# A change to a kernel

A Trainium2 kernel in raw Bass for eight cores. Each change is traced through the code before it is run; then its result is given, and at the end why.

## The inputs

From the reference program:

~~~python
kernel_name = 'mk_seq_postln_d1_jaxref_1024_49daa0'
def setup_inputs(seed: int = 0):
    np.random.seed(seed)
    _w = jnp.asarray
    def _L0_attn_setup():
        import jax, jax.numpy as jnp
        import numpy as np
        HEADS = 16
        EPS = 1e-06
        key = jax.random.key(seed)
        k0, k1, k2, k3, k4 = jax.random.split(key, 5)
        b, t, dim = (2, 2048, 1024)
        scale = 0.02
        return {'hidden_states': jax.random.normal(k0, (b, t, dim), dtype=jnp.float32), 'Wq': jax.random.normal(k1, (dim, dim), dtype=jnp.float32) * scale, 'Wk': jax.random.normal(k2, (dim, dim), dtype=jnp.float32) * scale, 'Wv': jax.random.normal(k3, (dim, dim), dtype=jnp.float32) * scale, 'Wo': jax.random.normal(k4, (dim, dim), dtype=jnp.float32) * scale}
    _L0_attn_in = _L0_attn_setup()
    def _L0_ffn_setup():
        import jax, jax.numpy as jnp
        import numpy as np
        B, S, IN, OUT = (4, 8192, 1024, 1024)
        EPS = 1e-06
        def _xla_quantized_matmul(x2d, weight_q, weight_scale):
            amax = jnp.max(jnp.abs(x2d), axis=-1, keepdims=True)
            x_scale = jnp.maximum(amax, EPS) / 127.0
            x_q = jnp.clip(jnp.round(x2d / x_scale), -128, 127).astype(jnp.int8)
            acc = jax.lax.dot_general(x_q, weight_q, (((1,), (1,)), ((), ())), preferred_element_type=jnp.int32)
            return acc.astype(jnp.float32) * x_scale * weight_scale[None, :]
        key = jax.random.key(seed)
        k1, k2, k3, k4 = jax.random.split(key, 4)
        x = jax.random.normal(k1, (B, S, IN), dtype=jnp.float32)
        weight_q = jax.random.randint(k2, (OUT, IN), -128, 128, dtype=jnp.int32).astype(jnp.int8)
        weight_scale = jax.random.uniform(k3, (OUT,), dtype=jnp.float32, minval=0.001, maxval=0.01)
        bias = jax.random.normal(k4, (OUT,), dtype=jnp.float32) * 0.01
        return {'x': x, 'weight_q': weight_q, 'weight_scale': weight_scale, 'bias': bias}
    _L0_ffn_in = _L0_ffn_setup()
    _d = {
        "L0_attn_hidden_states": _L0_attn_in["hidden_states"],
        "L0_attn_Wq": _L0_attn_in["Wq"],
        "L0_attn_Wk": _L0_attn_in["Wk"],
        "L0_attn_Wv": _L0_attn_in["Wv"],
        "L0_attn_Wo": _L0_attn_in["Wo"],
        "L0_ffn_weight_q": _L0_ffn_in["weight_q"],
        "L0_ffn_weight_scale": _L0_ffn_in["weight_scale"],
        "L0_ffn_bias": _L0_ffn_in["bias"],
    }
    _x0 = _d["L0_attn_hidden_states"]
    _d["L0_attn_hidden_states"] = jax.random.normal(jax.random.fold_in(jax.random.key(seed), 1), (8, 2048, 1024), dtype=_x0.dtype)
    del _x0
    return _d
~~~

## The kernel

This version passes the check below. Lines that stand in the diff are not repeated here, as marked.

~~~python
import contextlib
import numpy as np
import concourse.bass as bass
import concourse.mybir as mybir
from concourse.bass_utils import run_bass_kernel_spmd
F32 = mybir.dt.float32
F16 = mybir.dt.float16
I8 = mybir.dt.int8
AF = mybir.ActivationFunctionType
ALU = mybir.AluOpType
AX = mybir.AxisListType
NCORES = 8
T = 2048
D = 1024
H = 16
NT = T // 128
NCH = D // 128
NP = H // 2
QC = T // 512
RSQRT2 = 0.7071067811865476
QSCALE = 0.125
EPS_Z = 1e-6
EPS_LN = 1e-5
HMAGIC = 1536.0
# ... lines 25 to 31 stand in the diff
VB = 130
VROW = NP * VB
SUM_DOWN = 2.0 ** -11
class Sem:
    def __init__(self, handle, name):
        self.h = handle
        self.n = 0
        self.name = name
class Prog:
    ENGINES = ("sync", "gpsimd", "tensor", "scalar", "vector")
    def __init__(self, nc, stack):
        self.nc = nc
        self.stack = stack
        self.q = {e: [] for e in self.ENGINES}
        self.passed = {}
        self.done = {e: self.sem("done_" + e) for e in ("gpsimd", "tensor", "scalar", "vector")}
    def sem(self, name):
        return Sem(self.stack.enter_context(self.nc.semaphore(name)), name)
    def _queue(self, eng, fn, waits, sem, k):
        todo = []
        for tok in waits:
            if tok is None:
                continue
            s, v = tok
            key = (eng, s.name)
            if v <= 0 or self.passed.get(key, 0) >= v:
                continue
            self.passed[key] = v
            todo.append((s, v))
        self.q[eng].append((todo, fn, sem, k))
    def op(self, eng, fn, waits=(), inc=True):
        s = self.done[eng]
        self._queue(eng, fn, waits, s if inc else None, 1)
        if inc:
            s.n += 1
        return (s, s.n)
    def dma(self, eng, fn, sem, waits=()):
        self._queue(eng, fn, waits, sem, 16)
        sem.n += 16
        return (sem, sem.n)
    def emit(self):
        def play(eng, todo):
            for waits, fn, sem, k in todo:
                for s, v in waits:
                    eng.wait_ge(s.h, v)
                inst = fn(eng)
                if sem is not None:
                    inst.then_inc(sem.h, k)
        with self.nc.Block() as block:
            for name in self.ENGINES:
                todo = self.q[name]
                if not todo:
                    continue
                getattr(block, name)(lambda eng, todo=todo: play(eng, todo))
def build_nc():
    nc = bass.Bass("TRN2", target_bir_lowering=False,
                   dynamic_dma_scratch_size=4096)
    d_xtok = nc.dram_tensor("x_tok", [T, D], F32, kind="ExternalInput").ap()
    d_xT = nc.dram_tensor("xT", [QC, 128, NCH * 512], F32, kind="ExternalInput").ap()
    d_wq = nc.dram_tensor("wq", [NP, 128, D], F32, kind="ExternalInput").ap()
    d_wk = nc.dram_tensor("wk", [NP, 128, D], F32, kind="ExternalInput").ap()
    d_wv = nc.dram_tensor("wv", [2, 128, NCH * 512], F32, kind="ExternalInput").ap()
    d_wo = nc.dram_tensor("wo", [2, 128, NCH * 512], F32, kind="ExternalInput").ap()
    d_wf = nc.dram_tensor("wf", [2, 128, NCH * 512], I8, kind="ExternalInput").ap()
    d_wsb = nc.dram_tensor("wsb", [128, D], F32, kind="ExternalInput").ap()
# ... lines 97 to 103 stand in the diff
    def sb(name, cols, dt, at=None, parts=128):
        size = cols * {F32: 4, F16: 2, I8: 1}[dt]
        if at is None:
            at = place[0]
            place[0] += (size + 31) // 32 * 32
        return nc.alloc_sbuf_tensor_at(name, [parts, cols], dt, offset=at)
    kT = sb("kT", NP * T, F16)
    vx = sb("vx", NT * VROW, F16)
    qT = sb("qT", QRING * 512, F16)
    slot = [sb(f"slot{i}", NCH * 512, F16) for i in range(3)]
    wr = sb("wr", WRING * D, F16)
    wv = sb("wv_sb", 2 * NCH * 512, F16)
    wo = sb("wo_sb", 2 * NCH * 512, F16)
# ... lines 117 to 124 stand in the diff
    biasb = sb("biasb_sb", D, F32)
# ... lines 126 to 133 stand in the diff
    sel, fold, step = cst[:, 384:576], cst[:, 576:704], cst[:, 704:1216]
    x_slot = [1, 0, 2, 1]
    o_slot = [1, 0, 2, 0]
    assert place[0] <= nc.sbuf_usable_end, place[0]
    c_rs = consts[:, 0:1]
    c_eps = consts[:, 1:2]
    def st(i):
        return lambda a, b: stat[:, i * NT + a: i * NT + b]
    (S1a, S1b, SQ, MX, MN, M1, V1, MSQ, XS, RQ, S2, MM2, D1, S2a, S2b, SQ2) = [
        st(i) for i in range(16)]
    ps = [ctx.enter_context(nc.psum_tensor(f"ps{i}", [128, 1024], F32)) for i in range(2)]
    oab = ctx.enter_context(nc.psum_tensor("oab", [128, 1024], F32))
    fb = [ctx.enter_context(nc.psum_tensor(f"fb{i}", [128, 512], F32)) for i in range(2)]
    sem_c = {}
    tok_c = {}
    def load_c(name, dst, src):
        sem_c[name] = P.sem("c_" + name)
        tok_c[name] = P.dma("sync", lambda e: e.dma_start(dst[:, :], src), sem_c[name])
    load_c("cst", cst, d_cst)
    P.op("vector", lambda e: e.memset(consts[:, 0:1], RSQRT2), inc=False)
    P.op("vector", lambda e: e.memset(consts[:, 1:2], EPS_LN), inc=False)
    vx_ones = vx[:, :].rearrange("p (b g) -> p b g", g=VB)[:, :, 64:66]
    t_const = P.op("vector", lambda e: e.memset(vx_ones, 1.0))
    tok_x = {}
    def xs(c, fi, a=0, b=512):
        return slot[x_slot[c]][:, fi * 512 + a: fi * 512 + b]
    def load_x(c, pieces, waits=()):
        w = NCH // pieces
        for i in range(pieces):
            s = P.sem(f"x{c}_{i}")
            a, b = i * w * 512, (i + 1) * w * 512
            t = P.dma("gpsimd", lambda e, c=c, a=a, b=b: e.dma_start(
                slot[x_slot[c]][:, a:b], d_xT[c, :, a:b]), s, waits)
            for fi in range(i * w, (i + 1) * w):
                tok_x[(c, fi)] = t
    tok_w = {}
    ring_order = [(c, w, j) for c in range(QC) for w in ("wk", "wq") for j in range(NP)]
    ring_place = {key: i % WRING for i, key in enumerate(ring_order)}
    ring_used = {}
    ring_next = [0]
    sem_ring = [P.sem(f"ring{i}") for i in range(WRING)]
    def load_ring():
        i = ring_next[0]
        if i >= len(ring_order):
            return
        before = None
        if i >= WRING:
            before = ring_used.get(ring_order[i - WRING])
            if before is None:
                return
        ring_next[0] += 1
        c, w, j = ring_order[i]
        src = (d_wk if w == "wk" else d_wq)[j]
        k = i % WRING
        tok_w[ring_order[i]] = P.dma("gpsimd", lambda e: e.dma_start(
            wr[:, k * D:(k + 1) * D], src), sem_ring[k], [before])
    def load_w2(name, dst, src, half, pieces, waits=()):
        w = NCH // pieces
        for i in range(pieces):
            s = P.sem(f"{name}{half}_{i}")
            a, b = i * w * 512, (i + 1) * w * 512
            t = P.dma("gpsimd", lambda e, a=a, b=b: e.dma_start(
                dst[:, half * NCH * 512 + a: half * NCH * 512 + b], src[half, :, a:b]), s, waits)
            for fi in range(i * w, (i + 1) * w):
                tok_w[(name, half, fi)] = t
    load_ring()
    load_x(0, 4)
    for j in range(WRING - 1):
        load_ring()
    bank = {"n": 0, "free": [None, None]}
# ... lines 204 to 209 stand in the diff
        for i, (lhs, rhs, w) in enumerate(pairs):
            tok = P.op("tensor", lambda e, lhs=lhs, rhs=rhs, i=i: e.matmul(
                out, lhs, rhs, start=(i == 0), stop=(i == n - 1)),
                list(w) + (list(waits) if i == 0 else []), inc=(i == n - 1))
            if i == n - 1:
                box.append(tok)
            if i % per == per - 1:
                yield per
    evac_q = {}
    evac_k = {}
    evac_v = {}
    t_slast = {}
    t_xdone = {}
    def proj_qk(c, p, which):
        if which == "wq" and c * NP + p >= QRING:
            while t_slast.get(c * NP + p - QRING) is None:
                yield 0
        bk, bi, free = take()
        r = ring_place[(c, which, p)]
        pairs = []
        for fi in range(NCH):
            pairs.append((wr[:, r * D + fi * 128: r * D + (fi + 1) * 128], xs(c, fi),
                          [tok_x[(c, fi)], tok_w[(c, which, p)]]))
        box = []
        yield from mm8(bk[:, :], pairs, [free], box)
        ring_used[(c, which, p)] = box[0]
        t_xdone[c] = box[0]
        load_ring()
        if which == "wk":
            dst = kT[:, p * T + c * 512: p * T + (c + 1) * 512]
            tok = P.op("vector", lambda e: e.tensor_copy(dst, bk[:, :]), [box[0]])
            evac_k[(c, p)] = tok
        else:
            s = (c * NP + p) % QRING
            dst = qT[:, s * 512:(s + 1) * 512]
            tok = P.op("vector", lambda e: e.tensor_scalar(dst, bk[:, :], QSCALE, None, ALU.mult),
                       [box[0], t_slast.get(c * NP + p - QRING)])
            evac_q[(c, p)] = tok
        bank["free"][bi] = tok
    def proj_v(c, tt, half):
        kt = c * 4 + tt
        bk, bi, free = take()
        pairs = []
        for fi in range(NCH):
            pairs.append((xs(c, fi, tt * 128, (tt + 1) * 128),
                          wv[:, (half * NCH + fi) * 512:(half * NCH + fi + 1) * 512],
                          [tok_x[(c, fi)], tok_w[("wv", half, fi)]]))
        box = []
        yield from mm8(bk[:, :], pairs, [free], box)
        t_xdone[c] = box[0]
        base = kt * VROW + half * 4 * VB
        dst = vx[:, base: base + 4 * VB].rearrange("p (q g) -> p q g", g=VB)
        src = bk[:, :].rearrange("p (q a d) -> p q a d", a=2, d=64)
        P.op("vector", lambda e: e.tensor_copy(dst[:, :, 0:64], src[:, :, 0, :]), [box[0]], inc=False)
        tok = P.op("vector", lambda e: e.tensor_copy(dst[:, :, 66:130], src[:, :, 1, :]))
        evac_v[(c, tt, half)] = tok
        bank["free"][bi] = tok
    t_bs = {}
    def block_sums(c):
        for a, b in ((0, 3 * VB), (3 * VB, 6 * VB), (6 * VB, 8 * VB)):
            bk, bi, free = take()
            waits = [free, tok_c["cst"], t_const] + [evac_v[(c, tt, half)] for tt in range(4)
                                                     for half in range(2)]
            for j in range(4):
                kt = 4 * c + j
                tok = P.op("tensor", lambda e, j=j, kt=kt, bk=bk, a=a, b=b: e.matmul(
                    bk[:, 0:b - a], sel[:, 63 - j:191 - j], vx[:, kt * VROW + a: kt * VROW + b],
                    start=(j == 0), stop=(j == 3 and c == 0)), waits, inc=(j == 3 and c == 0))
                waits = []
                if j % 2:
                    yield 2
            if c:
                tok = P.op("tensor", lambda e, bk=bk, a=a, b=b: e.matmul(
                    bk[:, 0:b - a], fold, bs[(c - 1) % 2][:, a:b], start=False, stop=True),
                    [t_bs[c - 1]])
            dst = bs[c % 2]
            t = P.op("vector", lambda e, bk=bk, a=a, b=b: e.tensor_copy(dst[:, a:b], bk[:, 0:b - a]),
                     [tok, t_oconst.get(c - 2)])
            t = P.op("vector", lambda e, bk=bk, a=a, b=b: e.tensor_tensor(
                dst[64:128, a:b], bk[64:128, 0:b - a], dst[64:128, a:b], ALU.subtract), [t])
# ... lines 290 to 312 stand in the diff
        out.append(([(4 * c, 0, 512, 0)], 512, 128))
        out.append(([(4 * c + 2, 256, 256, 0)], 256, 128))
        out.append(([(4 * c + 3, 384, 128, 0), (4 * c + 1, 128, 384, 128)], 512, 256))
        return out
    gu = [0]
    def attention(c):
        seq = []
        for p in range(NP):
            tiles = u_tiles(c)
            for i, (subs, cols, diag) in enumerate(tiles):
                seq.append((p, i, len(tiles), subs, cols, diag, gu[0]))
                gu[0] += 1
        def scores(p, i, n, subs, cols, diag, g):
            pt = ps[g % 2]
            s = (c * NP + p) % QRING
            waits = [t_sq.get(g - 2), evac_q[(c, p)]]
            for k, (kt, qo, w, col) in enumerate(subs):
                waits.append(evac_k[(kt // 4, p)])
                for ab in range(2):
                    r = ab * 64
                    last = ab == 1 and k == len(subs) - 1
                    tok = P.op("tensor", lambda e, r=r, kt=kt, qo=qo, w=w, col=col, ab=ab: e.matmul(
                        pt[:, ab * 512 + col: ab * 512 + col + w],
                        kT[r:r + 64, p * T + kt * 128: p * T + (kt + 1) * 128],
                        qT[r:r + 64, s * 512 + qo: s * 512 + qo + w],
                        start=True, stop=True, tile_position=(r, 0)), waits, inc=last)
                    waits = []
            t_s[g] = tok
            if i == n - 1:
                t_slast[c * NP + p] = tok
            u = ub[g % NU]
            src = pt[:, :].rearrange("p (a w) -> p a w", a=2)[:, :, 0:cols]
            dst = u[:, :].rearrange("p (a w) -> p a w", a=2)[:, :, 0:cols]
            tok = P.op("scalar", lambda e: e.activation(dst, src, AF.Square, bias=c_rs, scale=RSQRT2),
                       [t_s[g], t_o.get(g - NU), t_const])
# ... lines 348 to 366 stand in the diff
                    last = ab == 1 and k == len(subs) - 1
                    tok = P.op("tensor", lambda e, base=base, qo=qo, w=w, col=col, ab=ab, k=k: e.matmul(
                        oab[:, ab * 512 + qo: ab * 512 + qo + w],
                        vx[:, base: base + 128],
                        u[:, ab * 512 + col: ab * 512 + col + w],
                        start=False, stop=(i == n - 1 and k == len(subs) - 1)),
                        waits + [evac_v[(kt // 4, kt % 4, p // 4)]], inc=last)
                    waits = []
            t_o[g] = tok
# ... lines 376 to 389 stand in the diff
                t = P.op("vector", lambda e: e.tensor_scalar(
# ... lines 391 to 397 stand in the diff
                    rzb[b][64:128, :], d_z[b, 512:1024][None, :].broadcast_to([64, 512])), sem_zb[b])
                def norm():
# ... lines 400 to 407 stand in the diff
            if j >= LOOK:
                outputs(*seq[j - LOOK])
            yield 1
    sem_xl = [P.sem(f"xl{i}") for i in range(NX1)]
    sem_ou = [P.sem(f"ou{i}") for i in range(NX1)]
    t_xl = {}
    t_out = {}
    t_x1 = {}
    t_sq1 = {}
    t_chain = {}
    t_xq = {}
    t_xqT = {}
    t_tr = {}
    t_r2 = {}
    t_ff = {}
    t_mm2 = {}
    t_odone = {}
    t_xb = {}
    t_junk = [None]
    quant = [0]
    def load_tile(t):
# ... lines 429 to 438 stand in the diff
            for p in range(NP):
                pairs.append((slot[o_slot[c]][:, p * 512 + tt * 128: p * 512 + (tt + 1) * 128],
                              wo[:, (half * NCH + p) * 512:(half * NCH + p + 1) * 512],
                              [t_norm[c * NP + p], tok_w[("wo", half, p)]]))
            box = []
            yield from mm8(bk[:, :], pairs, [free], box)
            t_odone[c] = box[0]
            acc = (S1a if half == 0 else S1b)(t, t + 1)
            xh = x1[b][:, half * 512:(half + 1) * 512]
# ... lines 448 to 461 stand in the diff
        t = V(lambda e: e.tensor_tensor(M1(a, b), S1a(a, b), S1b(a, b), ALU.add), [t_chain[t0 + 1]])
        t = V(lambda e: e.tensor_scalar(M1(a, b), M1(a, b), INV1024, None, ALU.mult), [t])
# ... lines 464 to 483 stand in the diff
            return
        quant[0] += 2
        for k in (t0, t0 + 1):
            bf = k % NX1
            t_xq[k] = P.op("vector", lambda e, k=k, bf=bf: e.tensor_scalar(
                xq[k % 2][:, :], x1[bf][:, :], S2(k, k + 1), MM2(k, k + 1), ALU.mult, ALU.add),
# ... lines 490 to 495 stand in the diff
        for j in range(NCH):
            tok = P.op("tensor", lambda e, j=j: e.transpose(
                pt[:, j * 128:(j + 1) * 128], xq[t % 2][:, j * 128:(j + 1) * 128], ident),
                waits, inc=(j == NCH - 1))
            waits = []
            if j % 4 == 3:
# ... lines 502 to 516 stand in the diff
            pairs = []
            for fi in range(NCH):
                pairs.append((xqT[t % 2][:, fi * 128:(fi + 1) * 128],
                              wf[:, (half * NCH + fi) * 512:(half * NCH + fi + 1) * 512],
                              [te, tok_w[("wf", half, fi)]]))
            box = []
            yield from mm8(bk[:, :], pairs, [free], box)
            t_ff[t] = box[0]
            xh = x1[b][:, half * 512:(half + 1) * 512]
            t1 = P.op("vector", lambda e, bk=bk, half=half: e.scalar_tensor_tensor(
                bk[:, :], bk[:, :], XS(t, t + 1), wsb[:, half * 512:(half + 1) * 512],
                ALU.mult, ALU.mult), [box[0], tok_c["wsb"]])
            acc = (S2a if half == 0 else S2b)(t, t + 1)
            tok = P.op("vector", lambda e, bk=bk, xh=xh, acc=acc: e.scalar_tensor_tensor(
# ... lines 531 to 540 stand in the diff
        t = V(lambda e: e.tensor_tensor(M1(a, b), S2a(a, b), S2b(a, b), ALU.add), [t_r2[t0 + 1]])
        t = V(lambda e: e.tensor_scalar(M1(a, b), M1(a, b), INV1024, None, ALU.mult), [t])
# ... lines 543 to 572 stand in the diff
            if kind == "K":
                yield from proj_qk(c, i, "wk")
            elif kind == "Q":
                yield from proj_qk(c, i, "wq")
            elif kind == "V":
                yield from proj_v(c, i % 4, i // 4)
            elif kind == "S":
                yield from block_sums(c)
# ... lines 581 to 587 stand in the diff
                yield from post(c - 1, [it])
    def drive(main, steps, fill, total):
# ... lines 590 to 596 stand in the diff
                if w is None:
                    live = False
                elif w == 0:
                    given += 0.01
# ... lines 601 to 649 stand in the diff
    return nc
_NC_CACHE = None
def kernel(L0_attn_hidden_states, L0_attn_Wq, L0_attn_Wk, L0_attn_Wv,
           L0_attn_Wo, L0_ffn_weight_q, L0_ffn_weight_scale, L0_ffn_bias):
    global _NC_CACHE
    hs = np.asarray(L0_attn_hidden_states, dtype=np.float32)
    assert hs.shape == (NCORES, T, D)
    def by_pairs(w):
        w = np.asarray(w, np.float32).T.reshape(NCH, 128, NP, 128)
        return np.ascontiguousarray(w.transpose(2, 1, 0, 3)).reshape(NP, 128, D)
    def by_halves(w, dt):
        w = np.asarray(w, dt).T.reshape(NCH, 128, 2, 512)
        return np.ascontiguousarray(w.transpose(2, 1, 0, 3)).reshape(2, 128, NCH * 512)
    wsb = np.ascontiguousarray(np.broadcast_to(
        np.asarray(L0_ffn_weight_scale, np.float32)[None, :], (128, D)))
    biasb = np.ascontiguousarray(np.broadcast_to(
        np.asarray(L0_ffn_bias, np.float32)[None, :], (128, D)))
    tri = np.triu(np.ones((128, 128), np.float16))
    tri2 = np.ascontiguousarray(np.concatenate([tri, tri], axis=1))
    identm = np.eye(128, dtype=np.float16)
    sel = np.zeros((128, 192), np.float16)
    sel[:, 64] = SUM_DOWN
    sel[:, 128] = SUM_DOWN
    fold = np.zeros((128, 128), np.float16)
    step = np.zeros((128, 512), np.float16)
    for r in (0, 64):
        fold[r:r + 5, 0] = 1.0
        fold[r:r + 5, 64] = 1.0
        step[r, :] = 0.5 / SUM_DOWN
        for i in range(1, 4):
            step[r + i, 128 * i:] = 0.5 / SUM_DOWN
    cst = np.ascontiguousarray(np.concatenate([tri2, identm, sel, fold, step], axis=1))
    if _NC_CACHE is None:
        _NC_CACHE = build_nc()
    nc = _NC_CACHE
    shared = {
        "wq": by_pairs(L0_attn_Wq), "wk": by_pairs(L0_attn_Wk),
        "wv": by_halves(L0_attn_Wv, np.float32), "wo": by_halves(L0_attn_Wo, np.float32),
        "wf": by_halves(L0_ffn_weight_q, np.int8), "wsb": wsb, "biasb": biasb,
        "cst": cst,
    }
    in_maps = []
    for i in range(NCORES):
        xt = hs[i].T.reshape(NCH, 128, QC, 512).transpose(2, 1, 0, 3)
        in_maps.append({
            "x_tok": np.ascontiguousarray(hs[i]),
            "xT": np.ascontiguousarray(xt).reshape(QC, 128, NCH * 512),
            **shared,
        })
    res = run_bass_kernel_spmd(nc, in_maps, core_ids=list(range(NCORES)))
    out = np.stack([res.results[i]["out"] for i in range(NCORES)], axis=0)
    return out.astype(np.float32)
~~~

## The check

Each version is built for the chip and then run in the instruction-level simulator with its race detector on. The run must end, and the outputs must be finite and agree with the reference within bounds. A version can fail by a data race, a semaphore race, a deadlock, NaN or inf, wrong values, a read of memory that it has not written, or a refusal by the build. The simulator fills memory that was never written with NaN and refuses most reads of bytes that still belong to an earlier tile.

## Change 1, to the kernel above

~~~diff
--- before.py
+++ after.py
@@ -25,7 +25,10 @@
 INV1024 = 1.0 / 1024.0
 INV127 = 1.0 / 127.0
 NU = 4
-LOOK = 2
+LOOK = 3
+NB = 6
+STEP_US = 0.86
+SLOT_US = 0.215
 QRING = 8
 NX1 = 4
 WRING = 7
@@ -97,7 +100,7 @@
     d_biasb = nc.dram_tensor("biasb", [128, D], F32, kind="ExternalInput").ap()
     d_cst = nc.dram_tensor("cst", [128, 1216], F16, kind="ExternalInput").ap()
     d_out = nc.dram_tensor("out", [T, D], F32, kind="ExternalOutput").ap()
-    d_z = nc.dram_tensor("zscr", [2, 1024], F32, kind="Internal").ap()
+    d_z = nc.dram_tensor("zscr", [NB, 1024], F32, kind="Internal").ap()
     ctx = contextlib.ExitStack()
     P = Prog(nc, ctx)
     place = [4224]
@@ -117,8 +120,9 @@
     wf = sb("wf_sb", 2 * NCH * 512, F16)
     x1 = [sb(f"x1{i}", D, F32) for i in range(NX1)]
     ub = [sb(f"u{i}", 1024, F16) for i in range(NU)]
-    osb = [sb(f"osb{i}", 1024, F32) for i in range(2)]
+    osb = [sb(f"osb{i}", 1024, F32) for i in range(2)] + x1
     rzb = [sb(f"rzb{i}", 512, F32) for i in range(2)]
+    rzb += [sb(f"rzb{i + 2}", 512, F32, at=place[0] + 2048 * i) for i in range(4)]
     xq = [sb(f"xq{i}", D, F16) for i in range(2)]
     xqT = [sb(f"xqT{i}", D, F16) for i in range(2)]
     wsb = sb("wsb_sb", D, F32)
@@ -126,8 +130,8 @@
     bs = [sb(f"bs{i}", VROW, F16) for i in range(2)]
     cst = sb("cst_sb", 1216, F16)
     consts = sb("consts", 8, F32)
-    zg = [sb(f"zg{i}", 16, F32, parts=64) for i in range(2)]
-    rz = [sb(f"rz{i}", 16, F32, parts=64) for i in range(2)]
+    zg = [sb(f"zg{i}", 16, F32, parts=64) for i in range(NB)]
+    rz = [sb(f"rz{i}", 16, F32, parts=64) for i in range(NB)]
     stat = sb("stat", 16 * NT, F32)
     junk = sb("junk", D, I8)
     tri2, ident = cst[:, 0:256], cst[:, 256:384]
@@ -204,6 +208,7 @@
     def take():
         i = bank["n"] % 2
         bank["n"] += 1
+        run_until(lambda: not callable(bank["free"][i]))
         return fb[i], i, bank["free"][i]
     def mm8(out, pairs, waits, box, per=2):
         n = len(pairs)
@@ -290,23 +295,30 @@
             bank["free"][bi] = t
         t_bs[c] = t
     t_oconst = {}
-    clock = {"step": 0}
+    clock = {"now": 0.0, "n": 0}
     later = []
-    def at_step(n, fn):
-        later.append((clock["step"] + n, fn))
-    def run_later(force=False):
-        while later and (force or later[0][0] <= clock["step"]):
-            later.pop(0)[1]()
+    def at(delay, fn):
+        later.append((clock["now"] + delay, clock["n"], fn))
+        clock["n"] += 1
+        later.sort(key=lambda x: x[:2])
+    def run_later():
+        while later and later[0][0] <= clock["now"]:
+            later.pop(0)[2]()
+    def run_until(there):
+        while not there():
+            clock["now"] = max(clock["now"], later[0][0])
+            later.pop(0)[2]()
     t_u = {}
     t_sq = {}
     t_o = {}
     t_s = {}
-    t_oev = [None]
+    t_oev = [None, None]
+    t_buf = {}
     t_norm = {}
-    sem_zg = [P.sem(f"zg{i}") for i in range(2)]
-    sem_zs = [P.sem(f"zs{i}") for i in range(2)]
-    sem_zb = [P.sem(f"zb{i}") for i in range(2)]
-    sem_mv = [P.sem(f"mv{i}") for i in range(2)]
+    sem_zg = [P.sem(f"zg{i}") for i in range(NB)]
+    sem_zs = [P.sem(f"zs{i}") for i in range(NB)]
+    sem_zb = [P.sem(f"zb{i}") for i in range(NB)]
+    sem_mv = [P.sem(f"mv{i}") for i in range(NB)]
     t_ofree = {}
     def u_tiles(c):
         out = [([(kt, 0, 512, 0)], 512, 0) for kt in range(4 * c)]
@@ -348,19 +360,23 @@
             t_sq[g] = tok
             if diag:
                 ud = u[:, :].rearrange("p (a w) -> p a w", a=2)[:, :, 0:diag]
-                tok = P.op("vector", lambda e: e.scalar_tensor_tensor(
-                    ud, ud, 0.5, tri2[:, None, 0:diag].broadcast_to([128, 2, diag]),
-                    ALU.add, ALU.mult), [t_sq[g], tok_c["cst"]])
-            t_u[g] = tok
+                def mask():
+                    t_u[g] = P.op("vector", lambda e: e.scalar_tensor_tensor(
+                        ud, ud, 0.5, tri2[:, None, 0:diag].broadcast_to([128, 2, diag]),
+                        ALU.add, ALU.mult), [t_sq[g], tok_c["cst"]])
+                at(1.0, mask)
+            else:
+                t_u[g] = tok
         def outputs(p, i, n, subs, cols, diag, g):
             u = ub[g % NU]
+            run_until(lambda: g in t_u)
             waits = [t_u[g]]
             if i == 0:
                 for ab in range(2):
                     base = p * VB + ab * 2
                     t_oconst[c] = P.op("tensor", lambda e, ab=ab, base=base: e.matmul(
                         oab[:, ab * 512: ab * 512 + 512], bs[c % 2][:, base: base + 128], step,
-                        start=True, stop=False), [t_oev[0], t_bs[c], t_const])
+                        start=True, stop=False), [t_oev[ab], t_bs[c], t_const])
             for k, (kt, qo, w, col) in enumerate(subs):
                 for ab in range(2):
                     base = kt * VROW + p * VB + ab * 2
@@ -376,14 +392,20 @@
             if i == n - 1:
                 finish(c * NP + p, p, tok)
         def finish(k, p, tok):
-            b = k % 2
-            tok = P.op("scalar", lambda e: e.copy(osb[b][:, :], oab[:, :]),
-                       [tok, t_norm.get(k - 2)])
-            t_oev[0] = tok
+            b = k % (NB if c == 0 else 2)
+            before = t_buf.get(b)
+            if before:
+                run_until(lambda: before[0] in t_norm)
+                before = t_norm[before[0]]
+            t_buf[b] = (k,)
+            t_oev[0] = P.op("scalar", lambda e: e.copy(osb[b][:, 0:512], oab[:, 0:512]),
+                            [tok, before])
+            t_oev[1] = P.op("vector", lambda e: e.tensor_copy(osb[b][:, 512:1024], oab[:, 512:1024]),
+                            [tok, before])
             P.dma("sync", lambda e: e.dma_start(zg[b][0:32, :], osb[b][64:65, 0:512]),
-                  sem_zg[b], [tok, t_norm.get(k - 2)])
+                  sem_zg[b], [t_oev[0], before])
             tz = P.dma("sync", lambda e: e.dma_start(zg[b][32:64, :], osb[b][62:63, 512:1024]),
-                       sem_zg[b])
+                       sem_zg[b], [t_oev[1]])
             tm = P.dma("sync", lambda e: e.dma_start(
                 osb[b][64:128, 0:512], osb[b][64:128, 512:1024]), sem_mv[b], [tz])
             def invert():
@@ -391,7 +413,7 @@
                     zg[b][:, :], zg[b][:, :], EPS_Z, None, ALU.add), [tz])
                 t = P.op("vector", lambda e: e.reciprocal(rz[b][:, :], zg[b][:, :]), [t])
                 ts = P.dma("sync", lambda e: e.dma_start(d_z[b], rz[b][:, :]), sem_zs[b],
-                           [t, t_norm.get(k - 2)])
+                           [t, before])
                 P.dma("sync", lambda e: e.dma_start(
                     rzb[b][0:64, :], d_z[b, 0:512][None, :].broadcast_to([64, 512])), sem_zb[b], [ts])
                 tb = P.dma("sync", lambda e: e.dma_start(
@@ -400,8 +422,8 @@
                     t_norm[k] = P.op("vector", lambda e: e.tensor_tensor(
                         slot[o_slot[c]][:, p * 512:(p + 1) * 512], osb[b][:, 0:512], rzb[b][:, :],
                         ALU.mult), [tb, tm, t_ofree[c]])
-                at_step(4 if c else 3, norm)
-            at_step(4 if c else 2, invert)
+                at(10.0 if c == 0 else 7.0, norm)
+            at(10.0 if c == 0 else 5.5, invert)
         for j in range(len(seq) + LOOK):
             if j < len(seq):
                 scores(*seq[j])
@@ -429,10 +451,13 @@
         b = t % NX1
         t_xl[t] = P.dma("gpsimd", lambda e: e.dma_start(
             x1[b][:, :], d_xtok[t * 128:(t + 1) * 128, :]), sem_xl[b],
-            [t_out.get(t - NX1)])
+            [t_out.get(t - NX1), t_norm[t + 2] if t < NX1 else None])
     def out_proj(t):
         c, tt = t // 4, t % 4
         b = t % NX1
+        run_until(lambda: all(c * NP + p in t_norm for p in range(NP)))
+        if t not in t_xl:
+            load_tile(t)
         for half in range(2):
             bk, bi, free = take()
             pairs = []
@@ -448,14 +473,16 @@
             tok = P.op("vector", lambda e, bk=bk, xh=xh, acc=acc: e.scalar_tensor_tensor(
                 xh, bk[:, :], 1.0, xh, ALU.mult, ALU.add, accum_out=acc), [box[0], t_xl[t]])
             bank["free"][bi] = tok
-        t_x1[t] = tok
-        t_sq1[t] = P.op("scalar", lambda e: e.activation(
-            junk[:, :], x1[b][:, :], AF.Square, accum_out=SQ(t, t + 1)),
-            [tok, t_junk[0]])
-        t_junk[0] = t_sq1[t]
         P.op("vector", lambda e: e.reduce_max(MX(t, t + 1), x1[b][:, :], AX.X), [tok], inc=False)
-        t_mn = P.op("vector", lambda e: e.tensor_reduce(MN(t, t + 1), x1[b][:, :], AX.X, ALU.min))
-        t_chain[t] = t_mn
+        t_chain[t] = P.op("vector", lambda e: e.tensor_reduce(
+            MN(t, t + 1), x1[b][:, :], AX.X, ALU.min))
+        def square():
+            t_sq1[t] = P.op("scalar", lambda e: e.activation(
+                junk[:, :], x1[b][:, :], AF.Square, accum_out=SQ(t, t + 1)), [tok, t_junk[0]])
+            t_junk[0] = t_sq1[t]
+            if t % 2:
+                at(3.5, lambda: chain1(t - 1))
+        at(1.2, square)
     def chain1(t0):
         a, b = t0, t0 + 2
         V = lambda fn, w: P.op("vector", fn, w)
@@ -464,20 +491,25 @@
         t = V(lambda e: e.tensor_tensor(MSQ(a, b), M1(a, b), M1(a, b), ALU.mult), [t])
         t = V(lambda e: e.scalar_tensor_tensor(V1(a, b), SQ(a, b), INV1024, MSQ(a, b),
                                                ALU.mult, ALU.subtract), [t, t_sq1[t0 + 1]])
-        ts = P.op("scalar", lambda e: e.activation(V1(a, b), V1(a, b), AF.Sqrt, bias=c_eps), [t])
+        tv = t
         t = V(lambda e: e.tensor_tensor(MX(a, b), MX(a, b), M1(a, b), ALU.subtract), [])
         t = V(lambda e: e.tensor_tensor(D1(a, b), M1(a, b), MN(a, b), ALU.subtract), [t])
         t = V(lambda e: e.tensor_tensor(MX(a, b), MX(a, b), D1(a, b), ALU.max), [t])
-        yield 0
-        t = V(lambda e: e.reciprocal(V1(a, b), V1(a, b)), [ts, t])
-        t = V(lambda e: e.tensor_tensor(XS(a, b), MX(a, b), V1(a, b), ALU.mult), [t])
-        t = V(lambda e: e.tensor_scalar(XS(a, b), XS(a, b), 1e-6, INV127, ALU.max, ALU.mult), [t])
-        t = V(lambda e: e.reciprocal(RQ(a, b), XS(a, b)), [t])
-        t = V(lambda e: e.tensor_tensor(S2(a, b), V1(a, b), RQ(a, b), ALU.mult), [t])
-        t = V(lambda e: e.tensor_tensor(MM2(a, b), M1(a, b), S2(a, b), ALU.mult), [t])
-        t = V(lambda e: e.tensor_scalar(MM2(a, b), MM2(a, b), -1.0, HMAGIC, ALU.mult, ALU.add), [t])
-        t_mm2[t0] = t
-        quantize()
+        def root():
+            ts = P.op("scalar", lambda e: e.activation(
+                V1(a, b), V1(a, b), AF.Sqrt, bias=c_eps), [tv])
+            at(1.8, lambda: scales(ts, t))
+        def scales(ts, t):
+            t = V(lambda e: e.reciprocal(V1(a, b), V1(a, b)), [ts, t])
+            t = V(lambda e: e.tensor_tensor(XS(a, b), MX(a, b), V1(a, b), ALU.mult), [t])
+            t = V(lambda e: e.tensor_scalar(XS(a, b), XS(a, b), 1e-6, INV127, ALU.max, ALU.mult), [t])
+            t = V(lambda e: e.reciprocal(RQ(a, b), XS(a, b)), [t])
+            t = V(lambda e: e.tensor_tensor(S2(a, b), V1(a, b), RQ(a, b), ALU.mult), [t])
+            t = V(lambda e: e.tensor_tensor(MM2(a, b), M1(a, b), S2(a, b), ALU.mult), [t])
+            t_mm2[t0] = V(lambda e: e.tensor_scalar(
+                MM2(a, b), MM2(a, b), -1.0, HMAGIC, ALU.mult, ALU.add), [t])
+            quantize()
+        at(1.5, root)
     def quantize():
         t0 = quant[0]
         if t0 not in t_mm2 or (t0 > 0 and t0 - 1 not in t_tr):
@@ -490,6 +522,7 @@
                 [t_mm2[t0], t_tr.get(k - 2)])
     def turn(t):
         b = t % NX1
+        run_until(lambda: t in t_xq)
         bk, bi, free = take()
         pt = bk[:, :].bitcast(F16)
         waits = [free, t_xq[t], tok_c["cst"]]
@@ -502,15 +535,19 @@
                 yield 1
         t_tr[t] = tok
         quantize()
-        te = P.op("scalar", lambda e: e.activation(xqT[t % 2][:, :], pt, AF.Copy, bias=-HMAGIC),
-                  [tok, t_ff.get(t - 2)])
-        bank["free"][bi] = te
-        t_xqT[t] = te
+        before = t_ff.get(t - 2)
+        def back():
+            t_xqT[t] = P.op("scalar", lambda e: e.activation(xqT[t % 2][:, :], pt, AF.Copy, bias=-HMAGIC),
+                            [tok, before])
+            bank["free"][bi] = t_xqT[t]
+        bank["free"][bi] = back
+        at(0.5, back)
         t_xb[t] = P.op("vector", lambda e: e.scalar_tensor_tensor(
             x1[b][:, :], x1[b][:, :], V1(t, t + 1), biasb[:, :], ALU.mult, ALU.add),
             [t_xq[t], tok_c["biasb"]])
     def ffn(t):
         b = t % NX1
+        run_until(lambda: t in t_xqT)
         te = t_xqT[t]
         for half in range(2):
             bk, bi, free = take()
@@ -531,10 +568,13 @@
                 xh, bk[:, :], 1.0, xh, ALU.mult, ALU.add, accum_out=acc), [t1, t_xb[t]])
             bank["free"][bi] = tok
         t_r2[t] = tok
-        t_sq1[(t, 2)] = P.op("scalar", lambda e: e.activation(
-            junk[:, :], x1[b][:, :], AF.Square, accum_out=SQ2(t, t + 1)),
-            [tok, t_junk[0]])
-        t_junk[0] = t_sq1[(t, 2)]
+        def square():
+            t_sq1[(t, 2)] = P.op("scalar", lambda e: e.activation(
+                junk[:, :], x1[b][:, :], AF.Square, accum_out=SQ2(t, t + 1)), [tok, t_junk[0]])
+            t_junk[0] = t_sq1[(t, 2)]
+            if t % 2:
+                at(2.5, lambda: chain2(t - 1))
+        at(1.8, square)
     def chain2(t0):
         a, b = t0, t0 + 2
         V = lambda fn, w: P.op("vector", fn, w)
@@ -543,30 +583,31 @@
         t = V(lambda e: e.tensor_tensor(MSQ(a, b), M1(a, b), M1(a, b), ALU.mult), [t])
         t = V(lambda e: e.scalar_tensor_tensor(D1(a, b), SQ2(a, b), INV1024, MSQ(a, b),
                                                ALU.mult, ALU.subtract), [t, t_sq1[(t0 + 1, 2)]])
-        ts = P.op("scalar", lambda e: e.activation(D1(a, b), D1(a, b), AF.Sqrt, bias=c_eps), [t])
-        yield 0
-        t = V(lambda e: e.reciprocal(D1(a, b), D1(a, b)), [ts])
-        for k in (t0, t0 + 1):
-            bf = k % NX1
-            tf = P.op("vector", lambda e, k=k, bf=bf: e.tensor_scalar(
-                x1[bf][:, :], x1[bf][:, :], M1(k, k + 1), D1(k, k + 1), ALU.subtract, ALU.mult),
-                [t])
-            t_out[k] = P.dma("sync", lambda e, k=k, bf=bf: e.dma_start(
-                d_out[k * 128:(k + 1) * 128, :], x1[bf][:, :]), sem_ou[bf], [tf])
+        tv = t
+        def root():
+            ts = P.op("scalar", lambda e: e.activation(
+                D1(a, b), D1(a, b), AF.Sqrt, bias=c_eps), [tv])
+            at(1.0, lambda: final(ts))
+        def final(ts):
+            t = V(lambda e: e.reciprocal(D1(a, b), D1(a, b)), [ts])
+            for k in (t0, t0 + 1):
+                bf = k % NX1
+                tf = P.op("vector", lambda e, k=k, bf=bf: e.tensor_scalar(
+                    x1[bf][:, :], x1[bf][:, :], M1(k, k + 1), D1(k, k + 1), ALU.subtract, ALU.mult),
+                    [t])
+                t_out[k] = P.dma("sync", lambda e, k=k, bf=bf: e.dma_start(
+                    d_out[k * 128:(k + 1) * 128, :], x1[bf][:, :]), sem_ou[bf], [tf])
+        at(0.9, root)
     def post(c, items):
         for it in items:
             kind, i = it[0], int(it[1])
             t = 4 * c + i
             if kind == "a":
                 yield from out_proj(t)
-            elif kind == "c":
-                yield from chain1(4 * c + 2 * i)
             elif kind == "t":
                 yield from turn(t)
             elif kind == "f":
                 yield from ffn(t)
-            elif kind == "d":
-                yield from chain2(4 * c + 2 * i)
     def proj(c, items):
         for it in items:
             kind, i = it[0], int(it[1])
@@ -581,7 +622,13 @@
     def phase(c, order):
         for it in order.split():
             if it[0] == "X":
-                load_x(c + 2, 4, [t_odone[c - 1]])
+                load_x(int(it[1]), 2, [t_odone[c - 1] if c else None])
+            elif it[0] == "O":
+                load_w2("wo", wo, d_wo, int(it[1]), 2)
+            elif it[0] == "W":
+                load_w2("wf", wf, d_wf, int(it[1]), 1)
+            elif it[0] == "T":
+                load_tile(4 * c - 4 + int(it[1]))
             elif it[0].isupper():
                 yield from proj(min(c + 1, QC - 1), [it])
             else:
@@ -590,7 +637,7 @@
         given = 0.0
         live = True
         for i, _ in enumerate(main):
-            clock["step"] += 1
+            clock["now"] += STEP_US
             run_later()
             while live and given < total * (i + 1) / steps:
                 w = next(fill, None)
@@ -601,49 +648,38 @@
                     break
                 else:
                     given += w
-        for w in fill:
-            pass
+                    clock["now"] += SLOT_US * w
+                    run_later()
+        drain_fill(fill)
     def drain_fill(fill):
         for w in fill:
-            clock["step"] += 1
+            clock["now"] += SLOT_US * w
             run_later()
     for half in range(2):
         load_w2("wv", wv, d_wv, half, 4)
-    for _ in proj(0, ["K%d" % i for i in range(8)] + ["Q%d" % i for i in range(8)]
-                  + ["V%d" % i for i in range(8)] + ["S0"]):
-        pass
+    drain_fill(proj(0, "K0 K1 K2 K3 K4 K5 K6 V0 V1 V2 V3".split()))
     load_x(1, 4)
+    drain_fill(proj(0, "V4 V5 V6 V7 S0 K7 Q0 Q1 Q2 Q3 Q4 Q5 Q6 Q7".split()))
     load_c("wsb", wsb, d_wsb)
     load_c("biasb", biasb, d_biasb)
-    for half in range(2):
-        load_w2("wo", wo, d_wo, half, 2)
-    load_x(2, 2)
-    for half in range(2):
-        load_w2("wf", wf, d_wf, half, 2)
     orders = [
-        "K0 K1 K2 K3 K4 K5 K6 K7 V0 V1 V2 V3 V4 V5 V6 V7 S0 Q0 Q1 Q2 Q3 Q4 Q5 Q6 Q7",
-        "K0 K1 K2 K3 a0 K4 a1 c0 K5 a2 t0 K6 a3 X0 t1 c1 K7 f0 V0 f1 d0 V1 t2 V2 t3 V3 f2 V4 f3 d1 "
-        "V5 V6 V7 S0 Q0 Q1 Q2 Q3 Q4 Q5 Q6 Q7",
-        "K0 K1 K2 K3 a0 K4 a1 c0 K5 a2 t0 K6 a3 t1 c1 K7 f0 V0 f1 d0 V1 t2 V2 t3 V3 f2 V4 f3 d1 "
-        "V5 V6 V7 S0 Q0 Q1",
-        "Q2 Q3 a0 a1 c0 Q4 a2 t0 Q5 t1 Q6 f0 Q7 a3 c1 f1 d0 t2 t3",
+        "K0 K1 X2 K2 K3 K4 K5 O0 K6 K7 V0 V1 V2 V3 O1 V4 V5 V6 V7 S0 Q0 Q1 Q2 Q3 Q4 Q5 Q6 Q7",
+        "T0 T1 K0 K1 T2 T3 K2 W0 W1 K3 a0 a1 X3 K4 K5 a2 a3 K6 K7 t0 V0 t1 f0 V1 f1 V2 V3 t2 V4 t3 f2 "
+        "V5 f3 V6 V7 S0 Q0 Q1 Q2 Q3 Q4 Q5 Q6 Q7",
+        "T0 T1 K0 K1 T2 T3 K2 K3 a0 a1 K4 K5 a2 a3 K6 K7 t0 V0 t1 f0 V1 f1 V2 V3 t2 V4 t3 f2 "
+        "V5 f3 V6 V7 S0 Q0 Q1",
+        "T0 T1 T2 T3 Q2 Q3 a0 a1 Q4 a2 Q5 a3 Q6 t0 Q7 t1 f0 f1 t2 t3",
     ]
-    cost = {"K": 8, "Q": 8, "V": 8, "S": 12, "X": 0, "a": 16, "t": 2, "f": 16, "c": 0, "d": 0}
+    cost = {"K": 8, "Q": 8, "V": 8, "S": 12, "a": 16, "t": 2, "f": 16}
     t_ofree[0] = t_xdone[0]
     for c in range(QC):
         if c:
-            for t in range(4 * c - 4, 4 * c):
-                load_tile(t)
             t_ofree[c] = t_xdone[c] if c < QC - 1 else t_odone[1]
-        total = sum(cost[it[0]] for it in orders[c].split())
+        total = sum(cost.get(it[0], 0) for it in orders[c].split())
         drive(attention(c), NP * (4 * c + 3) + LOOK, phase(c, orders[c]), total)
-    drain_fill(post(2, ["f2", "f3", "d1"]))
-    run_later(force=True)
-    run_later(force=True)
-    for t in range(12, 16):
-        load_tile(t)
-    drain_fill(post(3, ["a0", "a1", "c0", "a2", "a3", "c1", "t0", "t1", "f0", "f1", "d0",
-                        "t2", "t3", "f2", "f3", "d1"]))
+    drain_fill(post(2, ["f2", "f3"]))
+    drain_fill(post(3, ["a0", "a1", "a2", "a3", "t0", "t1", "f0", "f1", "t2", "t3", "f2", "f3"]))
+    run_until(lambda: not later)
     P.q["sync"].append(([t_out[k] for k in range(NT - NX1, NT)], lambda e: e.nop(), None, 0))
     P.emit()
     ctx.close()
~~~

### Trace

1. The diff, in order.
 - Constants: LOOK 2→3; new NB=6, STEP_US, SLOT_US.
 - `zscr` grows to NB rows. `osb` gains the four `x1` buffers. `rzb` gains four views at `place[0] + 2048*i`. `zg`, `rz` and the four z semaphores become NB deep.
 - `take` may run deferred work. The step clock becomes a microsecond clock (`at`, `run_later`, `run_until`).
 - The mask is deferred. `t_oev` is split per `oab` half, with VectorE copying the second. `finish` gets `t_buf`.
 - `load_tile` waits on `t_norm[t + 2]`. The chains, squares and `turn`'s evacuation become deferred closures.
 - `phase` gets O, W and T items, and its X item now takes the chunk from the item. The orders are rewritten and the start and tail reshaped.

2. The `rzb` views. Each is 512 fp32 = 2048 bytes, and `place` does not advance. The next four allocations are `xq[0..1]` and `xqT[0..1]`, D fp16 = 2048 bytes each, so the views land on exactly those four. Views 2..5 serve k=2..5, since `b = k % (NB if c == 0 else 2)`. `xq` is first written by `quantize`, which follows `out_proj(0)` and its `run_until(lambda: all(c * NP + p in t_norm ...))`. Norm and quantize are both VectorE ops; the quantize waits on a chain that descends from projections waiting on the t_norm tokens, so the order holds by semaphore.

3. `osb[2..5]` = `x1[0..3]`. Tile t in 0..3 overwrites the buffer used by k=t+2, and the load waits `t_norm[t + 2] if t < NX1`. That norm waits `[tb, tm, ...]`, so the move DMA and the z reads are complete. Matched.

4. Is `t_norm[5]` present when T3 runs, or is it a KeyError? k=5 finishes at seq index 17, issued at j=20 of 27 steps. Seven steps of 0.86 plus about 7.55 units at 0.215 give about 17.4 µs; K0 K1 and three steps of phase 1 add about 6 µs. The deferral is 10+10 µs plus up to about a step each. About 23.4 against 20–22: present, with small margin.

5. `finish`. ScalarE reads `oab[:, 0:512]` (one bank) and VectorE reads `oab[:, 512:1024]` (the next), both waiting on the last PV matmul's `tok`. Different banks do not collide. The next constant matmuls wait `t_oev[ab]` per half. The first z read waits `t_oev[0]`, the second `t_oev[1]`. The move waits `tz`, the full 32 for that use, so both reads land before row 64 is overwritten. k=6 takes b=0 with `t_buf[0]=(0,)`; k=8 takes b=0 with k=6. Reuse is covered by `before`.

6. `ub` reuse with LOOK=3 and NU=4. Scores g waits `t_o.get(g - NU)`. outputs(g-4) is queued at iteration g-1, before scores g, so the token exists. The mask is forced by `run_until(lambda: g in t_u)` before the PV matmuls. That holds.

7. `turn` parks a callable in `bank["free"][bi]`, and `take` runs deferred work until it is a token, so no matmul takes that bank without the evacuation wait.

8. Slot traffic, phase by phase, with `x_slot = [1, 0, 2, 1]` and `o_slot = [1, 0, 2, 0]`.
 - Slot 1 holds x of chunk 0, then the normalised output of chunk 0 (`t_ofree[0] = t_xdone[0]`), then x of chunk 3.
 - Slot 0: x of chunk 1, its output, then chunk 3's output after `t_odone[1]`; all of post(1) is queued in phase 2, before that token is taken.
 - Slot 2: X2 in phase 0 loads an unused slot, with no wait needed.

9. Does X3 wait for every reader of chunk 0's output? The phase 1 order reads `"... K3 a0 a1 X3 K4 K5 a2 a3 ..."`. Item X3 runs `load_x(int(it[1]), 2, [t_odone[c - 1] if c else None])`, taking `t_odone[0]` at that moment.
 - `out_proj` sets `t_odone[c] = box[0]` per half. When X3 is queued, only a0 and a1 have run, so the token is a1's second-half matmul.
 - a2 and a3 follow. They read `slot[o_slot[c]][:, p * 512 + tt * 128: ...]` with c=0, slot 1, tt=2 and 3: for p=0, columns 256:384 and 384:512.
 - X3's two DMAs write `slot[x_slot[3]]`, slot 1, columns 0:2048 and 2048:4096. All columns of a2 and a3 are covered.
 - The removed order was `"... a2 t0 K6 a3 X0 ..."`, where the token was a3's and covered every reader.

10. Could something else order them? X3's DMAs sit on the gpsimd queue and wait for a1's TensorE count only. a2's matmuls wait `t_norm`, `tok_w[("wo", ...)]`, the bank token and nothing of `tok_x[(3, fi)]`. K4 and K5 come between on TensorE, but they read chunk 2 in slot 2 and give X3 no wait on a2. Earlier ring loads ahead of X3 on gpsimd wait on ring uses before X3, not on a2. The read and the DMA write are therefore unordered both ways. The Trainium skill describes engines as independent processors joined only by semaphores, which is exactly what is missing here.

11. The extent. a2 starts after 16 matmuls of K4 and K5, a few microseconds; a 1 MiB fp16 destination fed from 2 MiB of fp32 takes about that or longer. So the overwrite can overlap the reads, and values of tokens 256..511 would then be x instead of attention output.

12. Remaining places. T0..T3 in phases 2 and 3 use `t_out.get(t - NX1)`; f3 is followed by at least 44 units, 9.5 µs plus steps, against about 6.2 µs of deferrals, so the tokens exist. The tail loads inside `out_proj` after chunk 3's norms, which take about 12.5 µs. No earlier fault appears.

13. Weighing. The build should finish, given the T3 margin. The race in step 9 has no closing wait on any schedule; wrong values would be its consequence. The forecast is that the race detector stops the run on slot 1, between X3's load and the a2 or a3 matmuls.

Verdict before the run: it fails with a data race (chance of passing: 4 in 100).

### Result

The version failed with a data race.

~~~text
RaceCondition: Single-core race (core 0)
READ(slot1_47) without proper synchronization with prior op WRITE(slot1_47) that updates x3_0 to 16, but this READ only waited on x3_0 >= 0. The prior op is SDMA packets on SWDGE queue 0 (qPoolDynamic) engines 0,1,2,3,4,5,6,7,8,9,10,11,12,13,14,15 (#71 on engine 0).
Prior Instruction I-603 :  PL DMACopy out=[dt.float16@slot1_47_set:[[4096, 128], [1, 2048]]] in=[dt.float32@xT_set+1572864:[[4096, 128], [1, 2048]]] queue=qPoolDynamic mode=Copy oob_is_err=True cce_op=AluOpType.bypass single_packet=False ant_dge_precooked=False  update:S[x3_0]+=16
Current Instruction I-1536 :  PE Matmult out=[dt.float32@fb0_set:[[512, 128], [1, 512]]] in=[dt.float16@wo_sb_51_set:[[8192, 128], [1, 512]], dt.float16@slot1_47_set+256:[[4096, 128], [1, 128]]] start_tensor_calc=True stop_tensor_calc=False tile_size=(128, 128) tile_position=(0, 0) 
~~~

## Trying a fix

Step 9 found this fault. I-603 is X3's first piece, adding 16 to x3_0. I-1536 reads slot1 from element 256, which is a2's p=0 operand, having waited only x3_0 >= 0. X3 must take its token after a3, the last reader; the order string is where the change moved it.

~~~diff
--- before.py
+++ after.py
@@ -665,5 +665,5 @@
     orders = [
         "K0 K1 X2 K2 K3 K4 K5 O0 K6 K7 V0 V1 V2 V3 O1 V4 V5 V6 V7 S0 Q0 Q1 Q2 Q3 Q4 Q5 Q6 Q7",
-        "T0 T1 K0 K1 T2 T3 K2 W0 W1 K3 a0 a1 X3 K4 K5 a2 a3 K6 K7 t0 V0 t1 f0 V1 f1 V2 V3 t2 V4 t3 f2 "
+        "T0 T1 K0 K1 T2 T3 K2 W0 W1 K3 a0 a1 K4 K5 a2 a3 X3 K6 K7 t0 V0 t1 f0 V1 f1 V2 V3 t2 V4 t3 f2 "
         "V5 f3 V6 V7 S0 Q0 Q1 Q2 Q3 Q4 Q5 Q6 Q7",
         "T0 T1 K0 K1 T2 T3 K2 K3 a0 a1 K4 K5 a2 a3 K6 K7 t0 V0 t1 f0 V1 f1 V2 V3 t2 V4 t3 f2 "
~~~

Queued after a3, X3 waits for a3's last matmul, and TensorE's count covers a2 too. Chunk 3 is first projected in phase 2, so its tokens still exist in time. X3 yields nothing and costs nothing, so the clock and deferred work keep their places. The gpsimd wait concerns work queued earlier, so no cycle forms. The remaining risk is a second race hidden behind this one, in the shared x1 or rzb buffers; their printed waits appear complete. Chance of passing: 88 in 100.

The patched version passed the check.

The run confirms that the named race is gone and that no other stops this schedule; the patched version was not run on a chip. The patch cures the fault, since `load_x` now takes a token that follows the last reader of chunk 0's output in slot 1. It gives up the chance for X3's load to overlap K4, K5, a2 and a3. X2 needs no such move, because it loads an unused slot.

## Why change 1 failed

The deciding rule is in `load_x(int(it[1]), 2, [t_odone[c - 1] if c else None])`: the token is read when the item is queued, so it covers only readers queued by then. The removed order kept the load behind a3. The Trainium skill's TensorE page says that matmuls complete in program order, so a3's last count covers a2 as well. A chip could, before the repair, feed raw x into the output projection for tokens 256 to 511 (not run).

The trace in hindsight. The forecast was right. Step 9 decided it: it fixed the token at a1 and gave a2's first columns as 256:384. Step 10 rightly found no other order. Recounted: 7 steps, each of 0.86 plus 7.56 units at 0.215, give 17.4 µs, and 44 units give 9.46 µs. Step 11's transfer time is an estimate that no run shows. That the first run got as far as the simulator settles step 4's doubt over `t_norm[5]`: the build raised no KeyError. The patched version's pass supports, in the simulator, the views of steps 2 and 3 and the reuse in steps 5 to 8.

To carry over. When a schedule string is reordered and a load's wait is a "latest reader so far" token taken as the item is queued, list every reader of the data that the load overwrites, and check that each is queued before the load and covered by its token, or is ordered before the load by some other wait.
